# Layer 1 node MLP and final layernorm merged into the run-sum stage, with the separate MLP stage gated to the other path

A Trainium2 kernel in raw Bass, reviewed for correctness before it was run.

## The reference

~~~python
import numpy as np
import jax
import jax.numpy as jnp
def _softmax(x, axis=-1):
    return jax.nn.softmax(x, axis=axis)
def _gelu(x):
    return jax.nn.gelu(x, approximate=True)
def _silu(x):
    return jax.nn.silu(x)
def _sigmoid(x):
    return jax.nn.sigmoid(x)
def _layernorm(x, axis=-1, eps=1e-05):
    m = jnp.mean(x, axis=axis, keepdims=True)
    v = jnp.var(x, axis=axis, keepdims=True)
    return (x - m) / jnp.sqrt(v + eps)
def _scatter_add(tgt, idx, src, axis=0):
    return tgt.at[idx].add(src)
def _segment_sum(src, seg, n):
    return jax.ops.segment_sum(src, seg, n)
kernel_name = 'mk_gnn_resnorm_d2_gnn_r8_a07035'
def setup_inputs(seed: int=0):
    np.random.seed(seed)
    _w = jnp.asarray
    def _rec_inputs():
        import jax
        import jax.numpy as jnp
        _gk = jax.random.key(seed)
        x = -0.000202 + 1 * jax.random.normal(jax.random.fold_in(_gk, 1), (12500, 64), jnp.float32)
        _s = jax.random.randint(jax.random.fold_in(_gk, 2), (100000,), 0, 12500, jnp.int32)
        _d = jax.random.randint(jax.random.fold_in(_gk, 3), (100000,), 0, 12500, jnp.int32)
        _loop = jnp.arange(12500, dtype=jnp.int32)
        src = jnp.concatenate([_s, _d, _loop])
        dst = jnp.concatenate([_d, _s, _loop])
        _o = jnp.argsort(dst, stable=True)
        src = src[_o]
        dst = dst[_o]
        edge_attr_64 = jax.random.uniform(jax.random.fold_in(_gk, 12), (212500, 64), jnp.float32, 0.0, 1)
        edge_weight = jax.random.uniform(jax.random.fold_in(_gk, 14), (212500,), jnp.float32, 0.0, 0.999998)
        return (x, src, dst, edge_attr_64, edge_weight)
    x, src, dst, edge_attr_64, edge_weight = _rec_inputs()
    def _L0_gnn_setup():
        import jax, jax.numpy as jnp
        import numpy as np
        N, E, D, K = (12500, 156250, 64, 64)
        key = jax.random.key(seed)
        ks = jax.random.split(key, 12)
        s = 1.0 / np.sqrt(D)
        return {'x': jax.random.normal(ks[0], (N, D), dtype=jnp.float32), 'i': jax.random.randint(ks[1], (E,), 0, N), 'j': jax.random.randint(ks[2], (E,), 0, N), 'rbf': jax.random.uniform(ks[3], (E, K), dtype=jnp.float32), 'Wf1': jax.random.uniform(ks[4], (D, K), jnp.float32, -s, s), 'bf1': jax.random.uniform(ks[5], (D,), jnp.float32, -s, s), 'Wf2': jax.random.uniform(ks[6], (D, D), jnp.float32, -s, s), 'bf2': jax.random.uniform(ks[7], (D,), jnp.float32, -s, s), 'Wl': jax.random.uniform(ks[8], (D, D), jnp.float32, -s, s), 'bl': jax.random.uniform(ks[9], (D,), jnp.float32, -s, s), 'gamma': jnp.ones((D,), jnp.float32), 'beta': jnp.zeros((D,), jnp.float32)}
    _L0_gnn_all = _L0_gnn_setup()
    _L0_gnn_in = {k: v for k, v in _L0_gnn_all.items() if k in ('Wf1', 'bf1', 'Wf2', 'bf2', 'Wl', 'bl', 'gamma', 'beta')}
    del _L0_gnn_all
    def _L1_gnn_setup():
        import jax, jax.numpy as jnp
        import numpy as np
        N_NODES = 6250
        N_EDGES = 100000
        D = 64
        key = jax.random.key(seed)
        ks = jax.random.split(key, 6)
        x = jax.random.normal(ks[0], (N_NODES, D), dtype=jnp.float32)
        edge_index = jax.random.randint(ks[1], (2, N_EDGES), 0, N_NODES, dtype=jnp.int64)
        edge_weight = jax.random.uniform(ks[2], (N_EDGES,), dtype=jnp.float32)
        s = 1.0 / np.sqrt(D)
        W1 = jax.random.normal(ks[3], (D, D), dtype=jnp.float32) * s
        b1 = jnp.zeros((D,), dtype=jnp.float32)
        W2 = jax.random.normal(ks[4], (D, D), dtype=jnp.float32) * s
        b2 = jnp.zeros((D,), dtype=jnp.float32)
        return {'x': x, 'edge_index': edge_index, 'edge_weight': edge_weight, 'W1': W1, 'b1': b1, 'W2': W2, 'b2': b2}
    _L1_gnn_all = _L1_gnn_setup()
    _L1_gnn_in = {k: v for k, v in _L1_gnn_all.items() if k in ('W1', 'b1', 'W2', 'b2')}
    del _L1_gnn_all
    return {'x': x, 'src': src, 'dst': dst, 'edge_attr_64': edge_attr_64, 'edge_weight': edge_weight, 'L0_gnn_Wf1': _L0_gnn_in['Wf1'], 'L0_gnn_bf1': _L0_gnn_in['bf1'], 'L0_gnn_Wf2': _L0_gnn_in['Wf2'], 'L0_gnn_bf2': _L0_gnn_in['bf2'], 'L0_gnn_Wl': _L0_gnn_in['Wl'], 'L0_gnn_bl': _L0_gnn_in['bl'], 'L0_gnn_gamma': _L0_gnn_in['gamma'], 'L0_gnn_beta': _L0_gnn_in['beta'], 'L1_gnn_W1': _L1_gnn_in['W1'], 'L1_gnn_b1': _L1_gnn_in['b1'], 'L1_gnn_W2': _L1_gnn_in['W2'], 'L1_gnn_b2': _L1_gnn_in['b2']}
def reference(x, src, dst, edge_attr_64, edge_weight, L0_gnn_Wf1, L0_gnn_bf1, L0_gnn_Wf2, L0_gnn_bf2, L0_gnn_Wl, L0_gnn_bl, L0_gnn_gamma, L0_gnn_beta, L1_gnn_W1, L1_gnn_b1, L1_gnn_W2, L1_gnn_b2):
    import jax
    import jax.numpy as jnp
    def _L0_gnn_ref(x, i, j, rbf, Wf1, bf1, Wf2, bf2, Wl, bl, gamma, beta):
        import jax, jax.numpy as jnp
        import numpy as np
        N, E, D, K = (12500, 156250, 64, 64)
        Wxh = x @ Wl.T + bl
        h = jax.nn.silu(rbf @ Wf1.T + bf1)
        f_ij = h @ Wf2.T + bf2
        msg = f_ij * Wxh[j]
        agg = jax.ops.segment_sum(msg, i, num_segments=x.shape[0])
        y = x + agg
        mu = jnp.mean(y, axis=-1, keepdims=True)
        var = jnp.var(y, axis=-1, keepdims=True)
        return (y - mu) * jax.lax.rsqrt(var + 1e-05) * gamma + beta
    def _L1_gnn_ref(x, edge_index, edge_weight, W1, b1, W2, b2):
        import jax, jax.numpy as jnp
        import numpy as np
        N_NODES = 6250
        N_EDGES = 100000
        D = 64
        src = edge_index[0]
        dst = edge_index[1]
        msg = x[src] * edge_weight[:, None]
        agg = jax.ops.segment_sum(msg, dst, num_segments=x.shape[0])
        h = agg + x
        h = jax.nn.relu(h @ W1 + b1)
        return h @ W2 + b2
    edge_index = jnp.stack([src, dst])
    x = _layernorm(x + _L0_gnn_ref(x, src, dst, edge_attr_64, L0_gnn_Wf1, L0_gnn_bf1, L0_gnn_Wf2, L0_gnn_bf2, L0_gnn_Wl, L0_gnn_bl, L0_gnn_gamma, L0_gnn_beta), axis=-1)
    x = _layernorm(x + _L1_gnn_ref(x, edge_index, edge_weight, L1_gnn_W1, L1_gnn_b1, L1_gnn_W2, L1_gnn_b2), axis=-1)
    return x
_drawn_inputs = setup_inputs
def setup_inputs(seed=0):
    import zlib
    import numpy as np
    out = dict(_drawn_inputs(seed))
    spreads = {'L0_gnn_gamma': (1.0, 0.2),
     'L0_gnn_beta': (0.0, 0.1),
     'L1_gnn_b1': (0.0, 0.1),
     'L1_gnn_b2': (0.0, 0.1)}
    factors = {}
    for name, (base, spread) in spreads.items():
        noise = np.random.default_rng([zlib.crc32(name.encode()), seed]).standard_normal(out[name].shape)
        drawn = base * np.exp(spread * noise) if base else spread * noise
        out[name] = jnp.asarray(drawn.astype(out[name].dtype))
    for name, factor in factors.items():
        out[name] = (out[name] * factor).astype(out[name].dtype)
    return out
~~~

## The kernel before

This version passed the check below.

Parts that the change does not touch are left out, as marked.

~~~python
from contextlib import ExitStack
import concourse.bass as bass
from concourse import mybir
F32 = mybir.dt.float32
BF16 = mybir.dt.bfloat16
I32 = mybir.dt.int32
ALU = mybir.AluOpType
ACT = mybir.ActivationFunctionType
AX = mybir.AxisListType
P = 128
D = 64
T = 8
S = 4
TQ = 4
ROWS_Q = TQ * P
PARTS = 3
SHARE = 2
LOADS = 4
BATCH = 2
W = D + 1
FAR = float(1 << 20)
CAPT = 18
CAP = CAPT * P
KEEP = 15 * P
STRIDE = CAP + T
RW = 3 * D + 4
RUN = 26
EXTRA = 30
LEVELS = 7
SW = 3 * D + 2
TAIL = 64
# ... lines 32 to 39 left out
def program(nc, n_nodes, n_edges, x, x_t, src, dst, dst_next, dst_rows, firsts, group_dst, ew, rbf, w, out, wxh_rows, x1_rows, sorted_rows, q_block_row,
            seed_rows, rel_rows, region_rows, run_rows, key_rows, part_rows):
    NB, NBP, NG, NQ = sizes(n_nodes, n_edges)
    NT = NG * T
    GH = -(-NG // P)
    GP = NG // GH
    NA = NBP // 8
    HG = 2
    assert NB * 4 <= 2048 and NBP >= NB + 1 and NA * T <= P and NG % (2 * HG) == 0
    QC = -(-NQ // P)
    FR = 32 if 32 * W <= NBP * D else 8
    FILL = sorted_rows.shape[0] // (P * FR)
    ctx = ExitStack()
    with ctx:
        def sb(name, shape, dt=F32):
            return ctx.enter_context(nc.sbuf_tensor(name, shape, dt))
        def pb(name, shape):
            return ctx.enter_context(nc.psum_tensor(name, shape, F32))
        def sem(name):
            return ctx.enter_context(nc.semaphore(name))
# ... lines 60 to 87 left out
        HELD = 4 * TQ * D // 2
# ... lines 89 to 170 left out
        PAIRS = NB * TQ + T
# ... lines 172 to 182 left out
        FZ = (CAP - KEEP) // P * RW // 2
# ... lines 184 to 212 left out
        def counting(layer, hi):
# ... lines 214 to 224 left out
            def vector(e):
# ... lines 226 to 246 left out
                M = NA * T
# ... lines 248 to 310 left out
        WX = 4
# ... lines 312 to 317 left out
        GN = NBP // T
# ... lines 319 to 693 left out
        def sorted_messages():
# ... lines 695 to 724 left out
            with nc.Block() as block:
# ... lines 726 to 750 left out
                def _(e):
# ... lines 752 to 756 left out
                    def filters(i, j):
                        e.wait_ge(m, count_of(i, j, 2))
                        e.wait_ge(f2, count_of(i, j))
                        e.activation(filters_t[j % 2], ps_f[:, :], ACT.Identity, bias=wts["bf2_col"][:, 0:1]).then_inc(fe, 1)
                    def high_part(i, j):
                        e.wait_ge(sc[j], i * (16 * T) + 16 * T)
# ... lines 763 to 786 left out
                def _(e):
                    seed(e, rk, h1, f2, xw, bk)
                    empty = block_iota[:, :, :].rearrange("p n t -> p (n t)")[:, 0:PAIRS]
                    e.matmul(ps_pairs[0:NB, 0:PAIRS], zeros[:, 0:NB], empty, start=True, stop=False).then_inc(f_zero, 1)
                    def hidden(i, j):
                        e.wait_ge(si, count_of(i, j, 2))
                        e.wait_ge(ld[j // BATCH], i * 16 + 16)
                        e.matmul(ps_hid[j % 2], wts["wf1"][:, :], inputs_t[j], start=True, stop=True).then_inc(h1, 1)
                    def blocks(i, j):
                        e.wait_ge(ww, count_of(i, j, 1))
# ... lines 797 to 817 left out
                    def outputs(i, j):
                        e.wait_ge(fe, count_of(i, j, 1))
                        e.wait_ge(si, count_of(i, j))
                        e.matmul(ps_f[:, :], wts["wf2"][:, :], hid[j % 2][:, :], start=True, stop=True).then_inc(f2, 1)
                    def back(i, j):
                        e.wait_ge(hw, count_of(i, j, 1))
# ... lines 824 to 848 left out
                    last.then_inc(f_all, 1)
                    e.matmul(ps_pairs[0:NB, 0:PAIRS], zeros[:, 0:NB], empty, start=False, stop=True).then_inc(f_zero, 1)
                @block.vector
                @gate
                def _(e):
# ... lines 854 to 867 left out
                    def earlier(i, j):
                        at = tiles(i, j)
                        e.wait_ge(c3, count_of(i, j, 1))
                        e.tensor_tensor(same[:, :, :], hi_s[:, at].unsqueeze(2).broadcast_to([P, T, T]),
                                        hi_s[:, at].unsqueeze(1).broadcast_to([P, T, T]), ALU.is_equal).then_inc(c1, 1)
                        e.wait_ge(sc[j], i * (16 * T) + 16 * T)
                        e.tensor_copy(rows_f[j][:, :, RW // 2 - 2:RW // 2], meta_f[:, at, :]).then_inc(me, 1)
                        e.wait_ge(c1, count_of(i, j))
                        e.tensor_tensor(same[:, :, :], same[:, :, :], before8[:, :, :], ALU.mult).then_inc(c2, 1)
                    def positions(i, j):
                        e.wait_ge(po, count_of(i, j, 1))
                        e.wait_ge(c2, count_of(i, j))
                        e.tensor_reduce(same8[:, :], same[:, :, :], AX.X, ALU.add).then_inc(c3, 1)
                        e.wait_ge(ww, count_of(i, j, 1))
                        e.wait_ge(rk, count_of(i, j))
                        e.wait_ge(ba, count_of(i, j, 1))
                        e.tensor_reduce(run[:, :], counts.rearrange("p (n t) -> p n t", t=TQ), AX.X, ALU.add).then_inc(bs, 1)
                        e.wait_ge(pr, count_of(i, j, 1))
                        e.wait_ge(bs, count_of(i, j))
# ... lines 887 to 891 left out
                        e.wait_ge(ww, count_of(i, j))
                        e.tensor_reduce(rank8[:, :], masked_n.rearrange("p n t -> p t n"), AX.X, ALU.add).then_inc(pr, 1)
                        e.wait_ge(pr, count_of(i, j))
                        e.tensor_tensor(rank8[:, :], rank8[:, :], same8[:, :], ALU.add).then_inc(pr2, 1)
                        e.wait_ge(pr2, count_of(i, j))
                        e.scalar_tensor_tensor(out=pos[j][:, :], in0=rank8[:, :], scalar=float(CAP), in1=start_f[:, tiles(i, j)],
                                               op0=ALU.min, op1=ALU.add).then_inc(po, 1)
                    def products(i, j):
                        e.wait_ge(bk, count_of(i, j, 1))
# ... lines 901 to 903 left out
                    def rest_part(i, j):
                        e.wait_ge(lw, count_of(i, j, 1))
                        e.wait_ge(hw, count_of(i, j))
                        e.tensor_tensor(left, msg, rows_b[j][:, :, 0:D], ALU.subtract).then_inc(r1, 1)
                    def low_part(i, j):
                        e.wait_ge(mw, count_of(i, j))
                        e.tensor_tensor(rows_b[j][:, :, 2 * D:3 * D], left, rows_b[j][:, :, D:2 * D],
                                        ALU.subtract).then_inc(lw, 1)
                    def steady(i, j):
                        products(i, j)
# ... lines 914 to 961 left out
        KW = -(-NB * CAPT // P) * P
# ... lines 963 to 970 left out
        def region_sums():
            own = stage_sems(1)
            R = 4
# ... lines 974 to 997 left out
            PAIRS_AT, COUNTS, STARTS, LOOKUP, LISTS = 2, 6, 14, 26, 36
# ... lines 999 to 1001 left out
            with nc.Block() as block:
# ... lines 1003 to 1014 left out
                def _(e):
                    for b in range(NB):
                        to = slice(b * CAPT, (b + 1) * CAPT)
                        e.wait_ge(ld[b % R], 16 * (b // R + 1))
                        e.copy(keys[:, :, to], ring_b[b % R][:, :, 3 * D:3 * D + 2].rearrange("p t k -> p k t")).then_inc(kc, 1)
                        e.copy(ew_k[:, to], ring_t[b % R][:, :, RW // 2 - 1]).then_inc(kd, 1)
                @block.tensor
                @gate
                def _(e):
                    for b in range(NB):
                        if b == COUNTS - 2:
                            e.wait_ge(d_, n_pairs)
                            e.matmul(ps_table[0:NB, 0:NB], by_octet, ident[0:NB, 0:NB], start=True, stop=False)
                            e.matmul(ps_table[0:NB, 0:NB], late_counts, ident[0:NB, 1:NB + 1], start=False, stop=True).then_inc(pt, 1)
                        if b == STARTS - 2:
                            e.wait_ge(d_, n_counts)
                            e.matmul(ps_rank[0:NB, 0:NB], tri[0:NB, 0:NB], extras_b, start=True, stop=True)
                            e.matmul(ps_cnt[:, 0:NB], ones[0:NB, :], extras_b, start=True, stop=True).then_inc(tot, 1)
                        if b == LOOKUP:
                            e.wait_ge(d_, n_starts)
                            e.matmul(ps_table[:, 0:2 * NB], zeros[0:NB, :], iota[0:NB, 0:2 * NB], start=True, stop=False)
                            for c in range(NB):
                                e.matmul(ps_table[0:EXTRA, 2 * c:2 * c + 2], chosen[:, c, :], firsts[:, c, :],
                                         start=False, stop=False)
                            e.matmul(ps_table[:, 0:2 * NB], shift[0:NB, :], mains.rearrange("p c k -> p (c k)"),
                                     start=False, stop=True).then_inc(tab, 1)
                        e.wait_ge(oh, b + 1)
                        if b >= R:
# ... lines 1043 to 1049 left out
                def _(e):
# ... lines 1051 to 1099 left out
                    def sums(b):
                        e.wait_ge(mm, b + 1)
                        e.tensor_reduce(agg[:, b, :], by_part(ps_sum[b % R]), AX.X, ALU.add).then_inc(red, 1)
                    for b in range(NB):
                        if b == PAIRS_AT:
# ... lines 1105 to 1122 left out
                def _(e):
                    for b in range(NB):
                        e.wait_ge(red, b + 1)
                        e.tensor_tensor(agg[:, b, :], agg[:, b, :], xs[:, b, :], ALU.add).then_inc(ad, 1)
        def split_x1():
            own = stage_sems(1)
# ... lines 1129 to 1131 left out
            KC = KW // P
# ... lines 1133 to 1135 left out
            with nc.Block() as block:
# ... lines 1137 to 1146 left out
                def _(e):
# ... lines 1148 to 1151 left out
                    for c, at in enumerate(chunks):
                        e.copy(x1_parts[:, at, 0, :], x1[:, at, :]).then_inc(h_, 1)
                        if c:
                            e.wait_ge(r_, c)
                            e.copy(x1_parts[:, chunks[c - 1], 1, :], agg[:, chunks[c - 1], :]).then_inc(m_, 1)
                    e.wait_ge(r_, len(chunks))
                    e.copy(x1_parts[:, chunks[-1], 1, :], agg[:, chunks[-1], :]).then_inc(m_, 1)
                @block.gpsimd
                @gate
                def _(e):
                    for c, at in enumerate(chunks):
                        e.wait_ge(h_, c + 1)
                        e.tensor_tensor(agg[:, at, :], x1[:, at, :], x1_parts[:, at, 0, :], ALU.subtract).then_inc(r_, 1)
                @block.vector
                @gate
                def _(e):
                    for c, at in enumerate(chunks):
                        e.wait_ge(m_, c + 1)
                        e.tensor_tensor(x1_parts[:, at, 2, :], agg[:, at, :], x1_parts[:, at, 1, :], ALU.subtract).then_inc(l_, 1)
                @block.sync
                @cleared(0)
# ... lines 1173 to 1177 left out
        def source_rows():
            own = stage_sems(0)
            KB, OB = 3, 3
            U = CAPT // 2
# ... lines 1182 to 1197 left out
            NU = 2 * NB
            half = lambda n: slice((n % 2) * U, (n % 2 + 1) * U)
            with nc.Block() as block:
# ... lines 1201 to 1203 left out
                def _(e):
# ... lines 1205 to 1218 left out
                    for u in range(OB):
                        e.wait_ge(st[u], 16 * len(range(u, NB, OB)))
                @block.vector
                @gate
                def _(e):
# ... lines 1224 to 1238 left out
                    def low_part(n):
                        e.wait_ge(mw, n + 1)
                        to = rows_b[n // 2 % OB][:, half(n), :]
                        e.tensor_tensor(to[:, :, 2 * D:3 * D], left[n % 3], to[:, :, D:2 * D], ALU.subtract).then_inc(lw, 1)
                    select(0)
                    for n in range(NU):
# ... lines 1245 to 1276 left out
                    def middle_part(n):
                        e.wait_ge(r1, n + 1)
                        e.copy(rows_b[n // 2 % OB][:, half(n), D:2 * D], left[n % 3]).then_inc(mw, 1)
                    for n in range(NU):
                        high_part(n)
                        if n:
                            middle_part(n - 1)
                    middle_part(NU - 1)
                @block.gpsimd
                @gate
                def _(e):
                    e.memset(flat[:, 0:OB * CAPT * SW // 2], 0.0).then_inc(z_, 1)
                    for n in range(NU):
                        e.wait_ge(hw, n + 1)
                        if n >= 3:
                            e.wait_ge(lw, n - 2)
                        e.tensor_tensor(left[n % 3], msg[n % 2], rows_b[n // 2 % OB][:, half(n), 0:D],
                                        ALU.subtract).then_inc(r1, 1)
        def run_sums():
            own = stage_sems(1)
            R = 5
            size = RUN * SW // 2
            at = P * RUN + RUN
            ring_d = [*(tmp_space[:, u * size:(u + 1) * size] for u in range(3)), spaces[1][:, at:at + size], spare[:, 0:size]]
            ring_d = [a.bitcast(BF16) for a in ring_d]
            ring_b = [a.rearrange("p (t w) -> p t w", w=SW) for a in ring_d]
            half = P * RUN // 2
            places = [spaces[1][:, u * half:(u + 1) * half].bitcast(BF16).rearrange("p (n t) -> p n t", t=RUN)
                      for u in range(2)]
            place = [spaces[1][:, 2 * half + u * (RUN // 2):2 * half + (u + 1) * (RUN // 2)].bitcast(BF16) for u in range(2)]
            ps_sum = [ps_t, ps_h, ps_f, ps_x]
            xg = [sem(f"t_xg{u}") for u in range(R)]
            pl, oh, mm, red, ad = (own(f"t_{k}") for k in ("pl", "oh", "mm", "red", "ad"))
            gate = only_if(near_i, True)
            with nc.Block() as block:
                block.sync(lambda e: clear_stage(e, 0))
                @block.gpsimd
                @gate
                def _(e):
                    def gather(c):
                        if c >= R:
                            e.wait_ge(mm, c - R + 1)
                        e.sem_inc(s_go, 1)
                        e.indirect_dma_start(
                            out=ring_d[c % R], out_offset=None, in_=run_rows,
                            in_offset=bass.IndirectOffsetOnAxis(ap=run_row[:, c:c + 1], axis=0),
                            bounds_check=NB * CAP, oob_is_err=False).then_inc(xg[c % R], 16)
                    for c in range(R):
                        gather(c)
                    for c in range(NB):
                        e.wait_ge(red, c + 1)
                        e.tensor_tensor(agg[:, c, :], agg[:, c, :], x1[:, c, :], ALU.add).then_inc(ad, 1)
                        if c + R < NB:
                            gather(c + R)
                @block.vector
                @gate
                def _(e):
                    e.memset(agg[:, NB:NBP, :], 0.0)
                    def sums(c):
                        e.wait_ge(mm, c + 1)
                        e.tensor_reduce(agg[:, c, :], by_part(ps_sum[c % 4]), AX.X, ALU.add).then_inc(red, 1)
                    for c in range(NB):
                        e.wait_ge(xg[c % R], 16 * (c // R + 1))
                        if c >= 2:
                            e.wait_ge(oh, c - 1)
                        e.tensor_tensor(place[c % 2], ring_b[c % R][:, :, 3 * D], valid[:, c, :], ALU.mult).then_inc(pl, 1)
                        e.wait_ge(pl, c + 1)
                        if c >= 2:
                            e.wait_ge(mm, c - 1)
                        e.tensor_tensor(places[c % 2], place[c % 2].unsqueeze(1).broadcast_to([P, P, RUN]),
                                        iota_rep[:, :, :], ALU.is_equal).then_inc(oh, 1)
                        if c:
                            sums(c - 1)
                    sums(NB - 1)
                @block.tensor
                @gate
                def _(e):
                    for c in range(NB):
                        e.wait_ge(oh, c + 1)
                        if c >= 4:
                            e.wait_ge(red, c - 3)
                        for t in range(RUN):
                            last = e.matmul(ps_sum[c % 4][:, 0:PARTS * D], places[c % 2][:, :, t],
                                            ring_b[c % R][:, t, 0:PARTS * D], start=(t == 0), stop=(t == RUN - 1))
                        last.then_inc(mm, 1)
        def reduce_rows(layer):
            found = carve(layer, (2, HELD), (LOADS, 2 * HELD), (2, TQ * P), (2, 4, D))
            rows_of = lambda a: a.rearrange("p (n d) -> p n d", d=D)
            at = 4 * LOADS * TQ * W
            early = [tmp_space[:, at + n * HELD:at + (n + 1) * HELD] for n in range(2 * LOADS)]
            parts = [[rows_of(a.bitcast(BF16)) for a in (early[u], early[LOADS + u], found[u % 2])]
                     for u in range(LOADS)]
            left = [rows_of(a) for a in found[2:2 + LOADS]]
            q_onehot = [a.bitcast(BF16).rearrange("p (t n) -> p t n", t=2 * TQ) for a in found[2 + LOADS:4 + LOADS]]
            sums = found[4 + LOADS:]
            slot_sums = lambda u: ps_agg[u % 2][:, 0:4 * D].rearrange("p (q d) -> p q d", d=D)
            data = [a.rearrange("p q t w -> p (q t) w")[:, :, 0:D] for a in q_rows]
            ld = [shared_sem(f"r_ld{u}") for u in range(LOADS)]
            oh, mm, ev, ac, p1, p2, p3, r1, r1_v = (
                shared_sem(f"r_{k}") for k in ("oh", "mm", "ev", "ac", "p1", "p2", "p3", "r1", "r1_v"))
            pool_tiles, vector_tiles = slice(0, 4 * TQ - SHARE), slice(4 * TQ - SHARE, 4 * TQ)
            only = only_if(flag_of(layer), False)
            passes = NQ // (4 * LOADS)
            def slot(i, u, back=0):
                return i * LOADS + (LOADS + 1 + u - back)
            def pair(i, k, back=0):
                return i * (2 * LOADS) + (2 * LOADS + 1 + k - back)
            def group(i, q, back=0):
# ... lines 1385 to 1387 left out
            with nc.Block() as block:
                @block.sync
                @only
                def _(e):
                    r = sorted_rows.rearrange("(c q p t) w -> c p q (t w)", q=4, p=P, t=TQ)
                    with e.Fori(0, passes) as i:
                        for u in range(LOADS):
                            e.wait_ge(oh, pair(i, 2 * u + 1, 2 * LOADS))
                            e.dma_start(q_rows[u].rearrange("p q t w -> p q (t w)"),
                                        r[bass.ds(i * LOADS + u, 1), :, :, :].rearrange("c p q n -> (c p) q n")
# ... lines 1398 to 1402 left out
                def _(e):
                    seed(e, p1, p2, ev, n=LOADS)
                    def first_part(i, u):
                        e.wait_ge(ld[u], i * 16 + 16)
                        e.wait_ge(mm, pair(i, 2 * u + 1, 2 * LOADS))
                        e.copy(parts[u][0], data[u]).then_inc(p1, 1)
                    def second_part(i, u):
# ... lines 1410 to 1412 left out
                    def take_sums(i, u):
                        e.wait_ge(ac, group(i, 4 * u + 3, 8))
                        e.wait_ge(mm, pair(i, 2 * u + 1))
                        e.copy(sums[u % 2], slot_sums(u)).then_inc(ev, 1)
                    for u in range(3):
                        first_part(0, u)
# ... lines 1419 to 1432 left out
                def _(e):
                    seed(e, r1, n=LOADS)
                    seed(e, ac, n=4 * LOADS)
                    def first_part(i, u):
                        e.wait_ge(p3, slot(i, u, LOADS))
                        e.wait_ge(p1, slot(i, u))
                        e.tensor_tensor(left[u][:, pool_tiles, :], data[u][:, pool_tiles, :],
                                        parts[u][0][:, pool_tiles, :], ALU.subtract).then_inc(r1, 1)
                    def add(i, u):
                        _, blocks = nc.values_load_multi_w_load_instructions(
                            q_row[0:1, bass.ds(i * (4 * LOADS) + u * 4, 4)], engines=[mybir.EngineType.Pool],
                            min_val=0, max_val=NB)
                        e.wait_ge(ev, slot(i, u))
                        for q, b in enumerate(blocks):
                            e.wait_ge(ac, group(i, 4 * u + q, 1))
                            to = agg[:, bass.ds(b, 1), :].rearrange("p b d -> p (b d)")
                            e.tensor_tensor(to, to, sums[u % 2][:, q, :], ALU.add).then_inc(ac, 1)
                    first_part(0, 0)
                    first_part(0, 1)
# ... lines 1452 to 1461 left out
                def _(e):
                    seed(e, mm, n=2 * LOADS)
                    with e.Fori(0, passes) as i:
                        for u in range(LOADS):
                            e.wait_ge(p3, slot(i, u))
                            e.wait_ge(ev, slot(i, u, 2))
                            for k in range(2):
                                e.wait_ge(oh, pair(i, 2 * u + k))
                                for n in range(2 * TQ):
                                    q, t = 2 * k + n // TQ, n % TQ
# ... lines 1472 to 1478 left out
                def _(e):
                    seed(e, oh, n=2 * LOADS)
                    seed(e, p3, r1_v, n=LOADS)
                    def first_part(i, u):
                        e.wait_ge(p3, slot(i, u, LOADS))
                        e.wait_ge(p1, slot(i, u))
                        e.tensor_tensor(left[u][:, vector_tiles, :], data[u][:, vector_tiles, :],
                                        parts[u][0][:, vector_tiles, :], ALU.subtract).then_inc(r1_v, 1)
                    def rows_onehot(i, u, k):
                        e.wait_ge(mm, pair(i, 2 * u + k, 2))
                        place = q_rows[u][:, 2 * k:2 * k + 2, :, D:D + 1]
                        e.tensor_tensor(q_onehot[k],
                                        place.rearrange("p q t w -> p (q t) w").broadcast_to([P, 2 * TQ, P]),
                                        iota[:, None, 0:P].broadcast_to([P, 2 * TQ, P]), ALU.is_equal).then_inc(oh, 1)
                    def sums_of(i, u, ahead):
                        e.wait_ge(ld[u], i * 16 + 16)
                        rows_onehot(i, u, 0)
                        e.wait_ge(p2, slot(i, u))
                        e.tensor_tensor(parts[u][2], left[u], parts[u][1], ALU.subtract).then_inc(p3, 1)
                        if ahead:
                            later(first_part, i, u + 1)
                        rows_onehot(i, u, 1)
                    first_part(0, 0)
                    with e.Fori(0, passes - 1) as i:
                        for u in range(LOADS):
                            sums_of(i, u, True)
                    for u in range(LOADS):
                        sums_of(passes - 1, u, u + 1 < LOADS)
        def center(e, step, at):
            a, n = agg[:, at, :], at.stop - at.start
            mean = stat[0][:, at]
            step(e.tensor_reduce(mean, a, AX.X, ALU.add))
            step(e.tensor_scalar(mean, mean, 1.0 / D, None, ALU.mult))
            return e.tensor_tensor(a, a, mean.unsqueeze(2).broadcast_to([P, n, D]), ALU.subtract)
        def sum_squares(e, at):
            return e.tensor_reduce(stat[0][:, at], tmp[:, at, :], AX.X, ALU.add)
        def root(e, at):
            return e.activation(stat[1][:, at], stat[0][:, at], ACT.Sqrt, scale=1.0 / D, bias=eps[:, 0:1])
        def scale(e, step, to, at):
            step(e.reciprocal(stat[0][:, at], stat[1][:, at]))
            by = stat[0][:, at].unsqueeze(2).broadcast_to([P, at.stop - at.start, D])
            return e.tensor_tensor(to[:, at, :], agg[:, at, :], by, ALU.mult)
        def square(e, at):
            return e.activation(tmp[:, at, :], agg[:, at, :], ACT.Square)
        def in_turn(n, *stages):
            for now in range(n + len(stages) - 1):
                for k, stage in enumerate(stages):
                    if 0 <= now - k < n:
                        stage(now - k)
        def node_update():
            own = stage_sems(0)
            d_, g_, cen, sq, var, rt, nrm, gam, cen2, sq2, var2, rt2, nrm2 = (own(f"n0_{k}") for k in (
                "d", "g", "cen", "sq", "var", "rt", "nrm", "gam", "cen2", "sq2", "var2", "rt2", "nrm2"))
            size = -(-NB // 7)
            chunks = [slice(b, min(b + size, NB)) for b in range(0, NB, size)]
            n = len(chunks)
            bc = lambda a, at: a[:, None, :].broadcast_to([P, at.stop - at.start, D])
            with nc.Block() as block:
                block.sync(lambda e: clear_stage(e, 1))
                @block.vector
                def _(e):
                    step = stepper(e, d_)
                    step(e.memset(x1[:, NB:NBP, :], 0.0))
                    e.memset(agg[:, NB:NBP, :], 0.0)
                    def first_center(c):
                        center(e, step, chunks[c]).then_inc(cen, 1)
                    def first_sum(c):
                        e.wait_ge(sq, c + 1)
                        sum_squares(e, chunks[c]).then_inc(var, 1)
                    def first_scale(c):
                        e.wait_ge(rt, c + 1)
                        scale(e, step, agg, chunks[c]).then_inc(nrm, 1)
                    def second_center(c):
                        e.wait_ge(gam, c + 1)
                        center(e, step, chunks[c]).then_inc(cen2, 1)
                    def second_sum(c):
                        e.wait_ge(sq2, c + 1)
                        sum_squares(e, chunks[c]).then_inc(var2, 1)
                    def second_scale(c):
                        e.wait_ge(rt2, c + 1)
                        scale(e, step, x1, chunks[c]).then_inc(nrm2, 1)
                    in_turn(n, first_center, first_sum, first_scale, lambda c: None,
                            second_center, second_sum, second_scale)
                @block.scalar
                def _(e):
                    def first_square(c):
                        e.wait_ge(cen, c + 1)
                        square(e, chunks[c]).then_inc(sq, 1)
                    def first_root(c):
                        e.wait_ge(var, c + 1)
                        root(e, chunks[c]).then_inc(rt, 1)
                    def second_square(c):
                        e.wait_ge(cen2, c + 1)
                        square(e, chunks[c]).then_inc(sq2, 1)
                    def second_root(c):
                        e.wait_ge(var2, c + 1)
                        root(e, chunks[c]).then_inc(rt2, 1)
                    in_turn(n, first_square, first_root, lambda c: None, lambda c: None,
                            second_square, second_root)
                @block.gpsimd
                def _(e):
                    step = stepper(e, g_)
                    for c, at in enumerate(chunks):
                        a, x_ = agg[:, at, :], xs[:, at, :]
                        step(e.tensor_tensor(x_, x_, bc(wts["beta"], at), ALU.add))
                        e.wait_ge(nrm, c + 1)
                        step(e.tensor_tensor(a, a, bc(wts["gamma"], at), ALU.mult))
                        e.tensor_tensor(a, a, x_, ALU.add).then_inc(gam, 1)
# ... lines 1587 to 1597 left out
                def _(e):
                    e.wait_ge(z_, 1)
                    with e.Fori(0, FILL) as c:
                        e.dma_start(fill[bass.ds(c, 1), :, :].rearrange("c p n -> (c p) n"), zero_rows).then_inc(f_, 16)
                    e.wait_ge(f_, 16 * FILL)
                if layer:
                    @block.vector
                    @gate
                    def _(e):
                        for s in shared.values():
                            e.sem_clear(s)
        def node_mlp():
            own = stage_sems(0)
            d_, t_, ev, h1, re, f2, f1, b_, cen, sq, var, rt, nrm, o_ = (own(f"n1_{k}") for k in (
                "d", "t", "ev", "h1", "re", "f2", "f1", "b", "cen", "sq", "var", "rt", "nrm", "o"))
            G = NBP // T
            blocks = [slice(g * T, (g + 1) * T) for g in range(G)]
            real = [slice(g * T, min((g + 1) * T, NB)) for g in range(G)]
            with nc.Block() as block:
                @block.gpsimd
                def _(e):
                    for g in range(G):
                        e.tensor_tensor(x1[:, blocks[g], :], x1[:, blocks[g], :],
                                        wts["b2"][:, None, :].broadcast_to([P, T, D]), ALU.add).then_inc(b_, 1)
                @block.vector
                def _(e):
                    step = stepper(e, d_)
                    def add_and_center(g):
                        e.wait_ge(f2, g + 1)
                        e.wait_ge(b_, g + 1)
                        step(e.tensor_tensor(agg[:, blocks[g], :], ps_f[:, :].rearrange("p (t d) -> p t d", d=D),
                                             x1[:, blocks[g], :], ALU.add))
                        e.sem_inc(f1, 1)
                        center(e, step, real[g]).then_inc(cen, 1)
                    def sum_(g):
                        e.wait_ge(sq, g + 1)
                        sum_squares(e, real[g]).then_inc(var, 1)
                    def scale_(g):
                        e.wait_ge(rt, g + 1)
                        scale(e, step, agg, real[g]).then_inc(nrm, 1)
                    in_turn(G, add_and_center, sum_, scale_)
                @block.tensor
                def _(e):
                    def transposes(g):
                        e.wait_ge(ev, g)
                        for k in range(T // 2):
                            pair = agg[:, g * T + 2 * k:g * T + 2 * k + 2, :].rearrange("p b d -> p (b d)")
                            last = e.transpose(ps_t[:, k * P:(k + 1) * P], pair, ident[:, :])
                        last.then_inc(t_, 1)
                    def products(g):
                        e.wait_ge(re, g)
                        e.wait_ge(ev, g + 1)
                        e.matmul(ps_h[:, :], wts["w1"][:, :], in_t[:, :], start=True, stop=True).then_inc(h1, 1)
                        if g + 1 < G:
                            transposes(g + 1)
                        e.wait_ge(f1, g)
                        e.wait_ge(re, g + 1)
                        for k in range(T // 2):
                            last = e.matmul(ps_f[:, k * P:(k + 1) * P], hid_t[:, k * P:(k + 1) * P],
                                            wts["w2"][:, :], start=True, stop=True)
                        last.then_inc(f2, 1)
                    transposes(0)
                    for g in range(G):
                        products(g)
                @block.scalar
                def _(e):
                    def hidden(g):
                        e.wait_ge(h1, g)
                        e.wait_ge(t_, g + 1)
                        e.activation(in_t[:, :], ps_t[:, :], ACT.Copy).then_inc(ev, 1)
                        e.wait_ge(f2, g)
                        e.wait_ge(h1, g + 1)
                        e.activation(hid_t[:, :], ps_h[:, :], ACT.Relu, bias=wts["b1"][:, 0:1]).then_inc(re, 1)
                    def square_(g):
                        e.wait_ge(cen, g + 1)
                        square(e, real[g]).then_inc(sq, 1)
                    def root_(g):
                        e.wait_ge(var, g + 1)
                        root(e, real[g]).then_inc(rt, 1)
                    in_turn(G, hidden, square_, root_)
                @block.sync
                def _(e):
                    r = out.rearrange("(b p) d -> p b d", p=P)
                    for g in range(G):
                        e.wait_ge(nrm, g + 1)
                        e.dma_start(r[:, real[g], :], agg[:, real[g], :]).then_inc(o_, 16)
                    e.wait_ge(o_, 16 * G)
        set_up()
        sorted_messages()
        reload(0)
        refill(0)
        count_again(0, hi_s)
        messages(0, hi_s, lo_s, dst_i, wxh_rows)
        reduce_rows(0)
        region_sums()
        node_update()
        split_x1()
        source_rows()
        run_sums()
        refill(1)
# ... lines 1698 to 1702 left out
def kernel(x, src, dst, edge_attr_64, edge_weight, L0_gnn_Wf1, L0_gnn_bf1, L0_gnn_Wf2, L0_gnn_bf2, L0_gnn_Wl,
# ... lines 1704 to 1709 left out
    NB, NBP, NG, NQ = sizes(n_nodes, n_edges)
# ... lines 1711 to 1725 left out
    GH = -(-NG // P)
# ... lines 1727 to 1754 left out
    ap = {k: nc.dram_tensor(k, a.shape, mybir.dt.from_np(a.dtype), kind="ExternalInput").ap() for k, a in arrays.items()}
    out = nc.dram_tensor("out", (NB * P, D), F32, kind="ExternalOutput").ap()
    wxh_rows = nc.dram_tensor("wxh_rows", (NBP * P, D), F32).ap()
    part_rows = nc.dram_tensor("part_rows", (NBP * P, PARTS * D), BF16).ap()
    x1_rows = nc.dram_tensor("x1_rows", (NB * P, D), F32).ap()
    sorted_rows = nc.dram_tensor("sorted_rows", (NQ * ROWS_Q, W), F32).ap()
    q_block_row = nc.dram_tensor("q_block_row", (1, -(-NQ // P) * P), I32).ap()
    seed_rows = nc.dram_tensor("seed_rows", (S, 16), BF16).ap()
    rel_rows = nc.dram_tensor("rel_rows", (NG * T, P), BF16).ap()
    region_rows = nc.dram_tensor("region_rows", (NB * STRIDE + P * T, RW // 2), F32).ap()
    run_rows = nc.dram_tensor("run_rows", (NB * CAP + TAIL, SW), BF16).ap()
    key_rows = nc.dram_tensor("key_rows", (-(-NB * CAPT // P) * P, P), BF16).ap()
# ... lines 1767 to 1773 left out
~~~

## The change

On the path where `near_i` holds, the node MLP, residual, layernorm and output store no longer wait for every block's run sum. Each group of eight finished blocks goes through transpose, two products, centering, scaling and store while later blocks are still being gathered and summed. Three otherwise unused PSUM banks carry the MLP, and `rest` holds the squares because `tmp_space` holds gather rings. `node_mlp` stays for the other path, gated with `only_if(near_i, False)`.

~~~diff
--- before.py
+++ after.py
@@ -1291,10 +1291,43 @@
                         if n >= 3:
                             e.wait_ge(lw, n - 2)
                         e.tensor_tensor(left[n % 3], msg[n % 2], rows_b[n // 2 % OB][:, half(n), 0:D],
                                         ALU.subtract).then_inc(r1, 1)
+        def center(e, step, at):
+            a, n = agg[:, at, :], at.stop - at.start
+            mean = stat[0][:, at]
+            step(e.tensor_reduce(mean, a, AX.X, ALU.add))
+            step(e.tensor_scalar(mean, mean, 1.0 / D, None, ALU.mult))
+            return e.tensor_tensor(a, a, mean.unsqueeze(2).broadcast_to([P, n, D]), ALU.subtract)
+        def sum_squares(e, at, squares=None):
+            return e.tensor_reduce(stat[0][:, at], tmp[:, at, :] if squares is None else squares, AX.X, ALU.add)
+        def root(e, at):
+            return e.activation(stat[1][:, at], stat[0][:, at], ACT.Sqrt, scale=1.0 / D, bias=eps[:, 0:1])
+        def scale(e, step, to, at):
+            step(e.reciprocal(stat[0][:, at], stat[1][:, at]))
+            by = stat[0][:, at].unsqueeze(2).broadcast_to([P, at.stop - at.start, D])
+            return e.tensor_tensor(to[:, at, :], agg[:, at, :], by, ALU.mult)
+        def square(e, at, squares=None):
+            return e.activation(tmp[:, at, :] if squares is None else squares, agg[:, at, :], ACT.Square)
+        def in_turn(n, *stages):
+            for now in range(n + len(stages) - 1):
+                for k, stage in enumerate(stages):
+                    if 0 <= now - k < n:
+                        stage(now - k)
         def run_sums():
             own = stage_sems(1)
+            d_, b_, tr, ev, h1, re, f2, f1, cen, sq, var, rt, nrm, o_ = (own(f"u_{k}") for k in (
+                "d", "b", "tr", "ev", "h1", "re", "f2", "f1", "cen", "sq", "var", "rt", "nrm", "o"))
+            G = -(-NB // T)
+            real = [slice(g * T, min((g + 1) * T, NB)) for g in range(G)]
+            pairs = [-(-(r.stop - r.start) // 2) for r in real]
+            squares = [rest[:, 0:(r.stop - r.start) * D].rearrange("p (b d) -> p b d", d=D) for r in real]
+            ps_in, ps_mid, ps_out = ps_rank, ps_cnt, ps_agg[0]
+            def in_step(now, stages):
+                for lag, stage in stages:
+                    for g in range(G):
+                        if real[g].stop - 1 + lag == now:
+                            stage(g)
             R = 5
             size = RUN * SW // 2
             at = P * RUN + RUN
             ring_d = [*(tmp_space[:, u * size:(u + 1) * size] for u in range(3)), spaces[1][:, at:at + size], spare[:, 0:size]]
@@ -1308,12 +1341,51 @@
             xg = [sem(f"t_xg{u}") for u in range(R)]
             pl, oh, mm, red, ad = (own(f"t_{k}") for k in ("pl", "oh", "mm", "red", "ad"))
             gate = only_if(near_i, True)
             with nc.Block() as block:
-                block.sync(lambda e: clear_stage(e, 0))
+                @block.sync
+                @cleared(0)
+                @gate
+                def _(e):
+                    r = out.rearrange("(b p) d -> p b d", p=P)
+                    for g in range(G):
+                        e.wait_ge(nrm, g + 1)
+                        e.dma_start(r[:, real[g], :], agg[:, real[g], :]).then_inc(o_, 16)
+                    e.wait_ge(o_, 16 * G)
+                @block.scalar
+                @gate
+                def _(e):
+                    def node_rows(g):
+                        e.wait_ge(h1, g)
+                        e.wait_ge(tr, g + 1)
+                        e.activation(in_t[:, 0:pairs[g] * P], ps_in[:, 0:pairs[g] * P], ACT.Copy).then_inc(ev, 1)
+                    def hidden(g):
+                        e.wait_ge(f2, g)
+                        e.wait_ge(h1, g + 1)
+                        e.activation(hid_t[:, 0:pairs[g] * P], ps_mid[:, 0:pairs[g] * P], ACT.Relu, bias=wts["b1"][:, 0:1]).then_inc(re, 1)
+                    def square_(g):
+                        e.wait_ge(var, g)
+                        e.wait_ge(cen, g + 1)
+                        square(e, real[g], squares[g]).then_inc(sq, 1)
+                    def root_(g):
+                        e.wait_ge(var, g + 1)
+                        root(e, real[g]).then_inc(rt, 1)
+                    for g in range(G):
+                        node_rows(g)
+                        hidden(g)
+                        if g < G - 2:
+                            square_(g)
+                            root_(g)
+                    for g in range(max(G - 2, 0), G):
+                        square_(g)
+                        root_(g)
                 @block.gpsimd
                 @gate
                 def _(e):
+                    def biased(g):
+                        e.wait_ge(ad, real[g].stop)
+                        e.tensor_tensor(x1[:, real[g], :], x1[:, real[g], :],
+                                        wts["b2"][:, None, :].broadcast_to([P, real[g].stop - real[g].start, D]), ALU.add).then_inc(b_, 1)
                     def gather(c):
                         if c >= R:
                             e.wait_ge(mm, c - R + 1)
                         e.sem_inc(s_go, 1)
@@ -1327,12 +1399,29 @@
                         e.wait_ge(red, c + 1)
                         e.tensor_tensor(agg[:, c, :], agg[:, c, :], x1[:, c, :], ALU.add).then_inc(ad, 1)
                         if c + R < NB:
                             gather(c + R)
+                        in_step(c, ((0, biased),))
                 @block.vector
                 @gate
                 def _(e):
+                    step = stepper(e, d_)
                     e.memset(agg[:, NB:NBP, :], 0.0)
+                    def add_and_center(g):
+                        e.wait_ge(f2, g + 1)
+                        e.wait_ge(b_, g + 1)
+                        step(e.tensor_tensor(agg[:, real[g], :],
+                                             ps_out[:, 0:(real[g].stop - real[g].start) * D].rearrange("p (t d) -> p t d", d=D),
+                                             x1[:, real[g], :], ALU.add))
+                        e.sem_inc(f1, 1)
+                        center(e, step, real[g]).then_inc(cen, 1)
+                    def sum_(g):
+                        e.wait_ge(sq, g + 1)
+                        sum_squares(e, real[g], squares[g]).then_inc(var, 1)
+                    def scale_(g):
+                        e.wait_ge(rt, g + 1)
+                        scale(e, step, agg, real[g]).then_inc(nrm, 1)
+                    last_part = ((7, add_and_center), (9, sum_), (10, scale_))
                     def sums(c):
                         e.wait_ge(mm, c + 1)
                         e.tensor_reduce(agg[:, c, :], by_part(ps_sum[c % 4]), AX.X, ALU.add).then_inc(red, 1)
                     for c in range(NB):
@@ -1346,20 +1435,45 @@
                         e.tensor_tensor(places[c % 2], place[c % 2].unsqueeze(1).broadcast_to([P, P, RUN]),
                                         iota_rep[:, :, :], ALU.is_equal).then_inc(oh, 1)
                         if c:
                             sums(c - 1)
+                        in_step(c, last_part)
                     sums(NB - 1)
+                    for c in range(NB, NB + 10):
+                        in_step(c, last_part)
                 @block.tensor
                 @gate
                 def _(e):
+                    def transposes(g):
+                        e.wait_ge(ev, g)
+                        e.wait_ge(ad, real[g].stop)
+                        for k in range(pairs[g]):
+                            pair = agg[:, g * T + 2 * k:g * T + 2 * k + 2, :].rearrange("p b d -> p (b d)")
+                            last = e.transpose(ps_in[:, k * P:(k + 1) * P], pair, ident[:, :])
+                        last.then_inc(tr, 1)
+                    def first_product(g):
+                        e.wait_ge(re, g)
+                        e.wait_ge(ev, g + 1)
+                        e.matmul(ps_mid[:, 0:pairs[g] * P], wts["w1"][:, :], in_t[:, 0:pairs[g] * P], start=True, stop=True).then_inc(h1, 1)
+                    def second_product(g):
+                        e.wait_ge(f1, g)
+                        e.wait_ge(re, g + 1)
+                        for k in range(pairs[g]):
+                            last = e.matmul(ps_out[:, k * P:(k + 1) * P], hid_t[:, k * P:(k + 1) * P],
+                                            wts["w2"][:, :], start=True, stop=True)
+                        last.then_inc(f2, 1)
+                    mlp = ((3, transposes), (4, first_product), (5, second_product))
                     for c in range(NB):
                         e.wait_ge(oh, c + 1)
                         if c >= 4:
                             e.wait_ge(red, c - 3)
                         for t in range(RUN):
                             last = e.matmul(ps_sum[c % 4][:, 0:PARTS * D], places[c % 2][:, :, t],
                                             ring_b[c % R][:, t, 0:PARTS * D], start=(t == 0), stop=(t == RUN - 1))
                         last.then_inc(mm, 1)
+                        in_step(c, mlp)
+                    for c in range(NB, NB + 5):
+                        in_step(c, mlp)
         def reduce_rows(layer):
             found = carve(layer, (2, HELD), (LOADS, 2 * HELD), (2, TQ * P), (2, 4, D))
             rows_of = lambda a: a.rearrange("p (n d) -> p n d", d=D)
             at = 4 * LOADS * TQ * W
@@ -1503,29 +1617,8 @@
                         for u in range(LOADS):
                             sums_of(i, u, True)
                     for u in range(LOADS):
                         sums_of(passes - 1, u, u + 1 < LOADS)
-        def center(e, step, at):
-            a, n = agg[:, at, :], at.stop - at.start
-            mean = stat[0][:, at]
-            step(e.tensor_reduce(mean, a, AX.X, ALU.add))
-            step(e.tensor_scalar(mean, mean, 1.0 / D, None, ALU.mult))
-            return e.tensor_tensor(a, a, mean.unsqueeze(2).broadcast_to([P, n, D]), ALU.subtract)
-        def sum_squares(e, at):
-            return e.tensor_reduce(stat[0][:, at], tmp[:, at, :], AX.X, ALU.add)
-        def root(e, at):
-            return e.activation(stat[1][:, at], stat[0][:, at], ACT.Sqrt, scale=1.0 / D, bias=eps[:, 0:1])
-        def scale(e, step, to, at):
-            step(e.reciprocal(stat[0][:, at], stat[1][:, at]))
-            by = stat[0][:, at].unsqueeze(2).broadcast_to([P, at.stop - at.start, D])
-            return e.tensor_tensor(to[:, at, :], agg[:, at, :], by, ALU.mult)
-        def square(e, at):
-            return e.activation(tmp[:, at, :], agg[:, at, :], ACT.Square)
-        def in_turn(n, *stages):
-            for now in range(n + len(stages) - 1):
-                for k, stage in enumerate(stages):
-                    if 0 <= now - k < n:
-                        stage(now - k)
         def node_update():
             own = stage_sems(0)
             d_, g_, cen, sq, var, rt, nrm, gam, cen2, sq2, var2, rt2, nrm2 = (own(f"n0_{k}") for k in (
                 "d", "g", "cen", "sq", "var", "rt", "nrm", "gam", "cen2", "sq2", "var2", "rt2", "nrm2"))
@@ -1612,15 +1705,18 @@
                 "d", "t", "ev", "h1", "re", "f2", "f1", "b", "cen", "sq", "var", "rt", "nrm", "o"))
             G = NBP // T
             blocks = [slice(g * T, (g + 1) * T) for g in range(G)]
             real = [slice(g * T, min((g + 1) * T, NB)) for g in range(G)]
+            gate = only_if(near_i, False)
             with nc.Block() as block:
                 @block.gpsimd
+                @gate
                 def _(e):
                     for g in range(G):
                         e.tensor_tensor(x1[:, blocks[g], :], x1[:, blocks[g], :],
                                         wts["b2"][:, None, :].broadcast_to([P, T, D]), ALU.add).then_inc(b_, 1)
                 @block.vector
+                @gate
                 def _(e):
                     step = stepper(e, d_)
                     def add_and_center(g):
                         e.wait_ge(f2, g + 1)
@@ -1636,8 +1732,9 @@
                         e.wait_ge(rt, g + 1)
                         scale(e, step, agg, real[g]).then_inc(nrm, 1)
                     in_turn(G, add_and_center, sum_, scale_)
                 @block.tensor
+                @gate
                 def _(e):
                     def transposes(g):
                         e.wait_ge(ev, g)
                         for k in range(T // 2):
@@ -1659,8 +1756,9 @@
                     transposes(0)
                     for g in range(G):
                         products(g)
                 @block.scalar
+                @gate
                 def _(e):
                     def hidden(g):
                         e.wait_ge(h1, g)
                         e.wait_ge(t_, g + 1)
@@ -1675,8 +1773,9 @@
                         e.wait_ge(var, g + 1)
                         root(e, real[g]).then_inc(rt, 1)
                     in_turn(G, hidden, square_, root_)
                 @block.sync
+                @gate
                 def _(e):
                     r = out.rearrange("(b p) d -> p b d", p=P)
                     for g in range(G):
                         e.wait_ge(nrm, g + 1)
~~~

## The check

The check is the build for the chip, then a run in the instruction-level simulator with its race detector on. The run must end, and the outputs must be finite and agree with the reference within bounds. The ways it can end:

A. it passes
B. a data race: two accesses to the same memory (SBUF, PSUM or DRAM) that nothing orders, a PSUM bank conflict among them
C. a semaphore race: a wait that different increments can meet, or an increment or clear that is not ordered with a wait and can change what the wait sees
D. deadlock or hang: instructions wait on each other for ever, whether the build finds the cycle, the simulator stops, or the run times out
E. NaN or inf turns up in an output or on the way
F. wrong values: finite, but they differ from the reference by more than the check allows
G. a read of memory that was never written or still holds another tile's data, or an access out of bounds
H. the build refuses the kernel: no space, an operand or instruction that the hardware rules do not allow, or a check of the builder such as low-precision accumulation
I. the chip stops the program with an error

## The review, before the run

Sizes: 12500 nodes give NB = 98 and G = 13. Groups 0 to 11 have eight blocks and four pairs. Group 12 is blocks 96 and 97, one pair. NB is even, so no transpose touches the padding blocks that `e.memset(agg[:, NB:NBP, :], 0.0)` writes.

**Deadlock.** This is the first risk, because four engines now wait on each other inside the block loop.
- PE runs group g at steps 8g+10, 8g+11 and 8g+12. Vector runs it at 8g+14, 8g+16 and 8g+17.
- Scalar does `root_(g-1)` before `node_rows(g)`. So `first_product(g)` at PE step 8g+11 needs Vector's `sum_(g-1)` at 8g+8. By then PE has issued 8g+12 block sums, and Vector needs only `mm` 8g+8.
- `add_and_center(g)` at 8g+14 needs PE through 8g+12, which needs `oh` 8g+13 and `red` 8g+9. Vector has already produced both.
- GpSimd never waits on the MLP, so gathers keep flowing.

**Tail.**
- Group 11 runs on PE at 98 to 100 and group 12 at 100 to 102. `range(NB, NB + 5)` covers these.
- Vector needs 102, 104, 105 for group 11 and 104, 106, 107 for group 12. `range(NB, NB + 10)` ends at 107.
- At step 104, `add_and_center(12)` precedes `sum_(11)`. It needs `hidden(12)`, and the `g < G - 2` split puts `hidden(12)` ahead of `square_(11)`. This closes.

**agg.** Vector writes block c (`red`), GpSimd adds x1 (`ad`), and PE reads after `e.wait_ge(ad, real[g].stop)`. Vector overwrites only after `f2`, which follows the transposes. The store follows `nrm`, and `e.wait_ge(o_, 16 * G)` drains all 13 stores.

**x1.** `biased` waits on `ad` for its whole group before changing x1. Vector reads x1 after `b_`. Each group increments `b_` once.

**PSUM and staging.**
- `ps_in`: `tr` before the read, `ev` before rewriting.
- `ps_mid`: `h1`, then `re`.
- `ps_out`: `f2`, then `f1`, which is raised after the stepped add completes.
- `in_t` is reused after `h1 >= g`, and `hid_t` after `f2 >= g`.
- Only `pairs[g] * P` columns are written and read, so the short group reads no unwritten column.
- The block sums use `ps_t`, `ps_h`, `ps_f` and `ps_x`; the MLP names three other tensors.

**Squares and statistics.** `rest` is one buffer for all groups. `e.wait_ge(var, g)` in `square_` holds back the overwrite until the previous reduction is done. `stat` columns are disjoint per group, and reuse within a group is ordered by `cen`, `sq`, `var` and `rt`.

**Semaphores.** Each new semaphore has one incrementing engine, or the store DMAs with a single final wait. `run_sums` draws from set 1 and clears set 0, which `node_mlp` uses, as before. `@cleared(0)` stands outside `@gate`, so the clear should stay unconditional, as in `split_x1`.

**Gating.** The two writers of `out` run under complementary values of `near_i`. Between them, `reduce_rows(1)` is gated off by its own flag. The earlier version already needed agg to survive those stages.

**Layout and numerics.** The pair transpose, the paired 128-row weights and the `(t d)` view match `node_mlp`. The arithmetic is unchanged.

**Least trust.** The placement of `in_t`, `hid_t` and `rest`, whose allocations are not shown. During `run_sums`, rings occupy tmp_space columns 0 to 7565, `spaces[1]` to column 5875 and `spare` to column 2521. `places`, `valid` and `iota_rep` are also live. If any of the three staging buffers overlaps these, unordered writes follow. The squares were moved off `tmp`, which points to a lifetime check having been made.

The next doubt is whether `ps_rank`, `ps_cnt` and `ps_agg[0]` are 512 columns wide and in banks of their own. `region_sums` already uses the first two beside its block sums. The explicit slices `[:, 0:NB]` and `[:, 0:4 * D]` suggest full-bank tensors.

Chances: A 0.70, B 0.11, C 0.02, D 0.04, E 0.01, F 0.03, G 0.03, H 0.05, I 0.01.

Forecast: A.

## The result

The version passed the check. It also gave the right result on a Trainium2 chip.

## An earlier try

An earlier version of this change failed with a data race:

~~~text
RaceCondition: Single-core race (core 0)
WRITE(x1_space) without proper synchronization with prior op READ(x1_space) which is Pool instruction #2021, but this WRITE is only synchronized with Pool instructions through #2015.
Prior Instruction I-18593 :  PL TensorTensor wait:S[stage1_17]>=1 out=[dt.float32@agg_set:[[6656, 128], [1, 64]]] in=[dt.float32@agg_set:[[6656, 128], [1, 64]], dt.float32@x1_space_set:[[6656, 128], [1, 64]]] op=AluOpType.add  update:S[stage1_18]++1
Current Instruction I-18648 :  PL TensorTensor out=[dt.float32@x1_space_set:[[6656, 128], [1, 512]]] in=[dt.float32@x1_space_set:[[6656, 128], [1, 512]], dt.float32@w_b2_set:[[64, 128], [0, 8], [1, 64]]] op=AluOpType.add  update:S[stage1_1]++1
~~~

From that version to this one:

~~~diff
--- before.py
+++ after.py
@@ -1376,18 +1376,19 @@
                             square_(g)
                             root_(g)
                     for g in range(max(G - 2, 0), G):
                         square_(g)
                         root_(g)
                 @block.gpsimd
                 @gate
                 def _(e):
                     def biased(g):
+                        e.wait_ge(ad, real[g].stop)
                         e.tensor_tensor(x1[:, real[g], :], x1[:, real[g], :],
                                         wts["b2"][:, None, :].broadcast_to([P, real[g].stop - real[g].start, D]), ALU.add).then_inc(b_, 1)
                     def gather(c):
                         if c >= R:
                             e.wait_ge(mm, c - R + 1)
                         e.sem_inc(s_go, 1)
                         e.indirect_dma_start(
                             out=ring_d[c % R], out_offset=None, in_=run_rows,
                             in_offset=bass.IndirectOffsetOnAxis(ap=run_row[:, c:c + 1], axis=0),
~~~

## Which parts matter

Each of these was run through the same check:

- the change without its part at lines 1316 to 1331 (from `def gather(c):`) of the kernel before: deadlocked ("DeadlockException: Deadlock detected! / simulate(): machine quiescent with 9 timeline(s) still parked — deadlock: /   core 0 I-18375: parked on SemWait { wait: SyncWait { sync_type: semaphore, id: 112, ant_name: Some("stage1_12"), wait_mode: sem_ge_imm, wait_value: Some(1), wait_reg: None }, receive_overhead_ns: 0 }")

## Why

**The path that ran.** Counting the `own(...)` names in `run_sums`, `b_` is `stage1_1`, `nrm` is `stage1_12`, `red` is `stage1_17` and `ad` is `stage1_18`. The tool texts use these names as that count predicts. The part-left-out run hung in the changed stage, so its gated bodies executed.

**x1 on the Pool engine.** For each block, GpSimd reads x1 in `e.tensor_tensor(agg[:, c, :], agg[:, c, :], x1[:, c, :], ALU.add).then_inc(ad, 1)`. Later, `biased` rewrites x1 for the whole group. Both instructions are on one engine.

The earlier try lacked `e.wait_ge(ad, real[g].stop)` and was reported as a race. The named read waits for `red` at 1, which is trip c = 0, and the named write covers 512 columns, a group of eight blocks. Block 0 lies in group 0 only.

The waits between the two instructions could not help. `red` and `mm` come from Vector and PE work that waits for no increment raised by that add. With the wait, group 0 starts only after eight `ad` increments. That one line separates the failing version from this one.

**The supply of `b_`.** `add_and_center(g)` holds `e.wait_ge(b_, g + 1)`, and only `biased` raises `b_`. `biased(0)` runs in GpSimd trip 7, and the waiter is in Vector trip 14. Without the definition and call of `biased`, nothing ever raises `b_`. Vector then stops before `scale_(0)`, and the first store waits for ever on `nrm`. The tool shows a wait for `stage1_12` at 1, which agrees. This is a missing increment, not a cycle.

**Order in the loop.** PE handles group g after block sums 8g+10, 8g+11 and 8g+12. Vector centers it at trip 8g+14, after giving PE every one-hot and `red` value those sums need. A Vector lag of 4 or less in place of 7 would put the wait ahead of the one-hot that block sum 8g+12 still needs; lags of 5 and 6 would still come after it (not run).

**Order in the tail.** The last group has two blocks, so groups 11 and 12 end two trips apart. At Vector step 104, `add_and_center(12)` precedes `sum_(11)`.

- Scalar runs `hidden(12)` before `square_(11)` because of `if g < G - 2`.
- Without that split, `root_(11)` would come before `hidden(12)` on Scalar. It would wait for `sum_(11)`, which on Vector stands behind a wait that needs `hidden(12)`. That is a cycle (not run).
- `range(NB, NB + 10)` reaches step 107, where `scale_(12)` raises the thirteenth `nrm`. One step fewer would leave the last store waiting (not run).

**Shared buffers.** `rest` holds every group's squares. `root_(g-1)` waits for `var` at g on Scalar before `square_(g)` can write, and `square_` repeats the wait. `in_t`, `hid_t` and the three MLP PSUM tensors each have a filled and an emptied semaphore. Each matmul into `ps_out` is a one-instruction group with its own columns, so clearing accumulation bits for the next does not damage the previous one.

**Not settled.** The allocations of `rest`, `in_t`, `hid_t` and the PSUM tensors are not printed. The passing run and its race detector speak for them. The far path, where gated `node_mlp` does the work, is not exercised by any run shown.

## On a chip

A simulator pass alone is not a run with the chip's own engine timing; the Trainium skill's page "PSUM — Partial Sum Buffer" says that two engines on one bank and quadrant at the same time raise an error and can give wrong data. Here the chip run also gave the right result, which covers the path taken with these inputs. Nothing shown says what the earlier try would have done on a chip.

## The review in hindsight

The forecast was right. The deciding steps were the count of engine steps and the tail count, where the review saw that `add_and_center(12)` comes before `sum_(11)` and that the `g < G - 2` split closes it. It also closed x1 with the right line: "`biased` waits on `ad` for its whole group before changing x1." It did not say why a wait on the engine's own earlier work is needed, and the earlier try shows that this was the critical point.

One statement is too loose. "GpSimd never waits on the MLP, so gathers keep flowing" overlooks that GpSimd waits for `red` from Vector, and Vector waits for MLP results, so a stalled MLP stops the gathers too. The review also says `e.wait_ge(var, g)` in `square_` holds back the overwrite of `rest`; the ordering it claims is right, though `root_(g-1)` has already made that wait on the same engine.

The remark that moving the squares off `tmp` "points to a lifetime check having been made" is a guess from appearances and closes nothing. The review rightly kept chance on B for it.

## What to carry to other kernels

When a later stage is moved into an earlier stage's loop, look for reads and overwrites that now share one engine, and check that a wait that covers the read, or an explicit drain, stands before the overwrite; the race detector did not accept program order on Pool. For each new wait, find the one instruction that raises the semaphore and count it for every group: leaving out the `b_` supplier stopped the whole machine. When the last group is shorter than the others, write out the order of stages on each engine again for the tail.
